# A change to a kernel

A Trainium2 kernel in raw Bass. Each change is traced through the code before it is run; then its result is given, and at the end why.

## The inputs

From the reference program:

~~~python
kernel_name = 'mk_hybrid_d2_jaxref_r8_68a1e7'
~~~

The reference program's inputs, by name, type and shape:

~~~text
L0_attn_a_x: float32 [2, 512, 256]
L0_attn_a_Wq: float32 [256, 2048]
L0_attn_a_Wk: float32 [256, 2048]
L0_attn_a_Wv: float32 [256, 2048]
L0_attn_a_Wo: float32 [2048, 256]
L0_attn_a_betas: float32 [1, 16, 1, 128]
L0_attn_b_Wq: float32 [256, 2048]
L0_attn_b_bq: float32 [2048]
L0_attn_b_Wk: float32 [256, 2048]
L0_attn_b_bk: float32 [2048]
L0_attn_b_Wv: float32 [256, 2048]
L0_attn_b_bv: float32 [2048]
L0_attn_b_Wo: float32 [2048, 256]
L0_attn_b_bo: float32 [256]
L0_ffn_gate_w: float32 [8, 256]
L0_ffn_shared_gate_w: float32 [1, 256]
L0_ffn_shared_gate_up_w: float32 [1408, 256]
L0_ffn_shared_down_w: float32 [256, 704]
L0_ffn_w13: float32 [8, 352, 256]
L0_ffn_w2: float32 [8, 256, 176]
L1_attn_a_Wq: float32 [256, 256]
L1_attn_a_bq: float32 [256]
L1_attn_a_Wk: float32 [64, 256]
L1_attn_a_bk: float32 [64]
L1_attn_a_Wv: float32 [64, 256]
L1_attn_a_bv: float32 [64]
L1_attn_a_Wo: float32 [256, 256]
L1_attn_a_bo: float32 [256]
L1_attn_b_Wq: float32 [256, 256]
L1_attn_b_Wk: float32 [256, 64]
L1_attn_b_Wv: float32 [256, 64]
L1_attn_b_Wout: float32 [256, 256]
L1_ffn_gate_w: float32 [8, 256]
L1_ffn_w1: float32 [8, 256, 352]
L1_ffn_w2: float32 [8, 176, 256]
L1_ffn_sw1: float32 [176, 256]
L1_ffn_sw2: float32 [176, 256]
L1_ffn_sw3: float32 [256, 176]
~~~

## The kernel

This version passes the check below. Parts that the changes do not touch are left out, as marked.

~~~python
import itertools
from contextlib import ExitStack
import concourse.bass as bass
from concourse import mybir
ALU = mybir.AluOpType
ACT = mybir.ActivationFunctionType
AX = mybir.AxisListType
F32 = mybir.dt.float32
F32R = mybir.dt.float32r
BF16 = mybir.dt.bfloat16
U32 = mybir.dt.uint32
P = 128
B, S, D = 2, 512, 256
TOK = B * S
NT = TOK // P
TB = S // P
DC = D // P
HALF = 512
NHALF = TOK // HALF
LN_EPS = 1e-5
NEG = -1e30
N_EXP, TOP_K, INTER = 8, 2, 176
# ... lines 23 to 26 left out
FFN_COLS = W_DOWN + D
def f32(ap):
    return ap.bitcast(F32)
# ... lines 30 to 33 left out
        self.engine, self.sem, self.n = engine, sem, 0
# ... lines 35 to 38 left out
def product(pe, out, stationary, moving, first, last):
    (sh, sl), (mh, ml) = stationary, moving
    pe.matmul(out, sh, mh, start=first, stop=False, skip_group_check=True)
    pe.matmul(out, sh, ml, start=False, stop=False, skip_group_check=True)
    return pe.matmul(out, sl, mh, start=False, stop=last, skip_group_check=True)
# ... lines 44 to 55 left out
    def __init__(self, nc, ctx, sem, name, res, banks, xn=None):
        sb = lambda what, shape: ctx.enter_context(nc.sbuf_tensor(f"{name}_{what}", shape, F32))
        self.res, self.banks = res, banks
# ... lines 59 to 63 left out
        self.normed, self.turned = sem("ln_normed"), sem("ln_turned")
# ... lines 65 to 110 left out
def ffn_stage(nc, name, res, weights, gate_w, owner_is_gated, renormalise):
    n_chunks = weights.shape[0]
    with ExitStack() as ctx:
        sem = ctx.enter_context(Semaphores(nc, name))
        sb = lambda what, shape, dt=F32: ctx.enter_context(nc.sbuf_tensor(f"{name}_{what}", shape, dt))
        banks = [ctx.enter_context(nc.psum_tensor(f"{name}_bank{i}", [P, HALF], F32)) for i in range(8)]
        acc = banks[:4]
        gate_bank = (banks[4], banks[6])
        up_bank = (banks[5], banks[7])
        norm = Norm(nc, ctx, sem, f"{name}_ln", res, [b[:] for b in banks[4:8]])
        w_raw = sb("w_raw", [P, 2, FFN_COLS])
        w_hi, w_lo = sb("w_hi", [P, 2, FFN_COLS], F32R), sb("w_lo", [P, 2, FFN_COLS], F32R)
# ... lines 123 to 125 left out
        probs, row_max, row_sum = sb("probs", [P, NT, N_EXP]), sb("row_max", [P, NT]), sb("row_sum", [P, NT])
# ... lines 127 to 136 left out
        w_loaded = [sem("w_loaded0"), sem("w_loaded1")]
        w_hi_done = [sem("w_hi_done0"), sem("w_hi_done1")]
# ... lines 139 to 143 left out
        exp_done, step = sem("exp_done"), sem("vector_step")
# ... lines 145 to 163 left out
            def split(parity, k, columns, done):
                raw = w_raw[:, parity, columns]
                pool.tensor_tensor(w_hi[:, parity, columns], raw, res.zero[:].broadcast_to(raw.shape),
                                   ALU.add).then_inc(w_hi_done[parity], 1)
                pool.wait_ge(w_hi_done[parity], k)
                pool.tensor_tensor(w_lo[:, parity, columns], raw, f32(w_hi[:, parity, columns]),
                                   ALU.subtract).then_inc(done[parity], 1)
# ... lines 171 to 352 left out
HEADS, DH = 16, 128
GROUP = 4
GROUPS = HEADS // GROUP
WIDE = GROUP * DH
UNIT_OF_ROW = (0, 0, 1, 2)
UNIT_ROWS = ((0, 1), (2,), (3,))
ROW_AT = (0, P, 0, 0)
def wide_stage(nc, name, res, t):
    scale = 1.0 / DH ** 0.5
    with ExitStack() as ctx:
        sem = ctx.enter_context(Semaphores(nc, name))
        sb = lambda what, shape, dt=F32: ctx.enter_context(nc.sbuf_tensor(f"{name}_{what}", shape, dt))
        banks = [ctx.enter_context(nc.psum_tensor(f"{name}_bank{i}", [P, HALF], F32)) for i in range(8)]
        acc, s_bank, t_bank, o_bank, fill_bank = banks[:2], banks[2:4], banks[4:6], banks[6], banks[7]
        ring = (*s_bank, *t_bank)
        norm = Norm(nc, ctx, sem, f"{name}_ln", res, [b[:] for b in ring])
        scratch = sb("scratch", [P, 2 * TB, HALF])
        wq_raw = scratch[:].rearrange("p (c a) n -> p c (a n)", c=DC)
        probs = scratch[:].rearrange("p (u r) n -> p u r n", u=2)
        probs_t = sb("probs_t", [P, TB, HALF])
        wq_hi, wq_lo = sb("wq_hi", [P, DC, HEADS * DH], F32R), sb("wq_lo", [P, DC, HEADS * DH], F32R)
        w_raw = sb("w_raw", [P, 3, DC * WIDE])
        w_hi, w_lo = sb("w_hi", [P, 3, DC * WIDE], F32R), sb("w_lo", [P, 3, DC * WIDE], F32R)
        bq, bk, bv = sb("bq", [P, HEADS]), sb("bk", [P, GROUP]), sb("bv", [P, WIDE])
        bo = sb("bo", [P, D])
        q, k, v = sb("q", [P, B, GROUP * S]), sb("k", [P, B, GROUP, S]), sb("v", [P, B, TB, WIDE])
        neg_max, row_sum = sb("neg_max", [P, 4 * GROUP]), sb("row_sum", [P, 4 * GROUP])
        o_hi, o_lo = sb("o_hi", [P, S], F32R), sb("o_lo", [P, S], F32R)
        wq_loaded, wq_hi_done, wq_split = sem("wq_loaded"), sem("wq_hi_done"), sem("wq_split")
        w_loaded = [sem(f"w_loaded{p}") for p in "kvo"]
        w_hi_done = sem("w_hi_done")
        w_split = [sem(f"w_split{p}") for p in "kvo"]
        bias_loaded, bk_loaded, bv_loaded, bq_scaled = sem("bias_loaded"), sem("bk_loaded"), sem("bv_loaded"), sem("bq_scaled")
        k_ready, v_ready, q_ready = sem("k_ready"), sem("v_ready"), sem("q_ready")
        k_done, v_done, q_done = sem("k_done"), sem("v_done"), sem("q_done")
        scores_ready, max_done, exp_done, inverse_done, probs_done = (
            sem("scores_ready"), sem("max_done"), sem("exp_done"), sem("inverse_done"), sem("probs_done"))
        turned, probs_t_done = sem("turned"), sem("probs_t_done")
        o_ready, o_hi_done, o_lo_done, out_done = sem("o_ready"), sem("o_hi_done"), sem("o_lo_done"), sem("out_done")
        bo_added, acc_read = sem("bo_added"), sem("acc_read")
# ... lines 393 to 399 left out
        def units(engine, unit):
            with engine.Fori(0, GROUPS - 1) as i:
                for b in range(B):
                    unit(i, b, True)
            for b in range(B):
                unit(GROUPS - 1, b, b == 0)
# ... lines 406 to 431 left out
            def split(i):
                for p, used in enumerate((k_ready, v_ready, out_done)):
                    pool.wait_ge(used, B * GROUP * i)
                    pool.wait_ge(w_loaded[p], 16 * i + 16)
                    pool.tensor_tensor(w_hi[:, p, :], w_raw[:, p, :], res.zero[:].broadcast_to([P, DC * WIDE]),
                                       ALU.add).then_inc(w_hi_done, 1)
                    pool.wait_ge(w_hi_done, 3 * i + p + 1)
                    pool.tensor_tensor(w_lo[:, p, :], w_raw[:, p, :], f32(w_hi[:, p, :]),
                                       ALU.subtract).then_inc(w_split[p], 1)
# ... lines 441 to 483 left out
            def scores(b, h, n, u):
                if u == 2:
                    pe.wait_ge(exp_done, 4 * n + 2)
                for r in UNIT_ROWS[u]:
                    to = score_bank(h, r)
                    pe.matmul(to, q[:, b, h * S + r * P:h * S + (r + 1) * P], k[:, b, h, 0:(r + 1) * P],
                              start=r == UNIT_ROWS[u][0], stop=False, skip_group_check=True)
                    last = pe.matmul(to[:, r * P:(r + 1) * P], res.ident_bf[:], res.causal[:],
                                     start=False, stop=True, skip_group_check=True)
                last.then_inc(scores_ready, 1)
            def turn(h, n, u):
                if u == 2:
                    pe.wait_ge(probs_t_done, 3 * n + 1)
                for r in UNIT_ROWS[u]:
                    pe.wait_ge(probs_done, 4 * n + r + 1)
                    for j in range(r + 1):
                        at = ROW_AT[r] + j * P
                        last = pe.transpose(turned_bank(h, u)[:, at:at + P], probs[:, h % 2, r, j * P:(j + 1) * P], res.ident[:])
                last.then_inc(turned, 1)
            def attend(b, h, n):
                pe.wait_ge(probs_t_done, 3 * n + 3)
                for j in range(TB):
                    last = pe.matmul(o_bank[:, j * P:S], v[:, b, j, h * DH:(h + 1) * DH], probs_t[:, j, j * P:S],
                                     start=j == 0, stop=j == TB - 1, skip_group_check=True)
                last.then_inc(o_ready, 1)
            def project_out(h, n):
                pe.wait_ge(o_lo_done, n + 1)
                for j in range(TB):
                    at = slice(j * P, (j + 1) * P)
                    last = product(pe, acc[j // 2][:, j % 2 * D:(j % 2 + 1) * D], (o_hi[:, at], o_lo[:, at]),
                                   (w_hi[:, 2, h * D:(h + 1) * D], w_lo[:, 2, h * D:(h + 1) * D]), h == 0 and j % 2 == 0,
                                   h == GROUP - 1)
                last.then_inc(out_done, 1)
# ... lines 517 to 561 left out
        def _(act):
# ... lines 563 to 568 left out
            def exponentials(h, n, u):
                for r in UNIT_ROWS[u]:
                    act.wait_ge(max_done, 4 * n + max(r, 1) + 1)
                    act.activation(probs[:, h % 2, r, 0:(r + 1) * P], score_bank(h, r), ACT.Exp,
                                   bias=neg_max[:, 4 * h + r:4 * h + r + 1],
                                   accum_out=row_sum[:, 4 * h + r:4 * h + r + 1]).then_inc(exp_done, 1)
            def turned_back(h, n, u):
                act.wait_ge(turned, 3 * n + u + 1)
                for r in UNIT_ROWS[u]:
                    from_ = turned_bank(h, u)[:, ROW_AT[r]:ROW_AT[r] + (r + 1) * P].rearrange("p (j q) -> p j q", q=P)
                    last = act.activation(probs_t[:, 0:r + 1, r * P:(r + 1) * P], from_, ACT.Copy)
                last.then_inc(probs_t_done, 1)
            def unit(i, b, more):
                U = B * i + b
                for h in range(GROUP):
# ... lines 584 to 600 left out
                    act.wait_ge(o_ready, n + 1)
                    act.activation(o_hi[:], o_bank[:], ACT.Copy).then_inc(o_hi_done, 1)
                    next_fill()
                    if follows:
                        exponentials(*after, 2)
# ... lines 606 to 609 left out
            act.wait_ge(wq_split, 1)
            for u in range(3):
                exponentials(0, 0, u)
            units(act, unit)
        @block.vector
        def _(dve):
            norm.vector(dve)
            dve.wait_ge(wq_hi_done, 1)
            dve.tensor_tensor(wq_lo[:], wq_raw, f32(wq_hi[:]), ALU.subtract).then_inc(wq_split, 1)
            dve.wait_ge(bias_loaded, 32)
            dve.tensor_scalar(bq[:], bq[:], scale, None, ALU.mult).then_inc(bq_scaled, 1)
            dve.wait_ge(bq_scaled, 1)
            def evacuated(U, i, b, kind, f, bank):
                if kind == "q":
                    dve.wait_ge(q_ready, 4 * U + f + 1)
                    to = q[:, b, :].rearrange("p (t s) -> p s t", s=HEADS)[:, 4 * f:4 * f + 4, :]
                    dve.scalar_tensor_tensor(to, bank[:].rearrange("p (s t) -> p s t", s=4), scale,
                                             spread(bq[:, 4 * f:4 * f + 4], P), ALU.mult, ALU.add).then_inc(q_done, 1)
                if kind == "v":
                    if f == 0:
                        dve.wait_ge(bv_loaded, 16 * i + 16)
                    dve.wait_ge(v_ready, TB * U + f + 1)
                    dve.tensor_tensor(v[:, b, f, :], bank[:], bv[:], ALU.add).then_inc(v_done, 1)
            def row_max(h, n, u):
                dve.wait_ge(scores_ready, 3 * n + u + 1)
                for r in UNIT_ROWS[u]:
                    dve.tensor_reduce(neg_max[:, 4 * h + r:4 * h + r + 1], score_bank(h, r), AX.X, ALU.max,
                                      negate=True).then_inc(max_done, 1)
            def normalise(h, n, u):
                for r in UNIT_ROWS[u]:
                    one = row_sum[:, 4 * h + r:4 * h + r + 1]
                    dve.wait_ge(exp_done, 4 * n + r + 1)
                    dve.reciprocal(one, one).then_inc(inverse_done, 1)
                    dve.wait_ge(inverse_done, 4 * n + r + 1)
                    mine = probs[:, h % 2, r, 0:(r + 1) * P]
                    dve.tensor_scalar(mine, mine, one, None, ALU.mult).then_inc(probs_done, 1)
            def add_to_stream(U, b):
                dve.wait_ge(out_done, GROUP * (U + 1))
                for a in range(2):
                    two = res.x[:, b * TB + 2 * a:b * TB + 2 * a + 2, :]
                    dve.tensor_tensor(two, acc[a][:].rearrange("p (t d) -> p t d", d=D), two, ALU.add).then_inc(acc_read, 1)
            def unit(i, b, more):
                U = B * i + b
                for h in range(GROUP):
                    n = GROUP * U + h
                    after, follows = ((h + 1) % GROUP, n + 1), more or h + 1 < GROUP
                    fills = fills_of_step(i, b, h) if more else iter(())
                    next_fill = lambda: [evacuated(*x, fill_bank) for x in itertools.islice(fills, 1)]
                    if follows:
                        row_max(*after, 0)
                        row_max(*after, 1)
                        normalise(*after, 0)
                        normalise(*after, 1)
                    next_fill()
                    dve.wait_ge(o_hi_done, n + 1)
                    dve.tensor_tensor(o_lo[:], o_bank[:], f32(o_hi[:]), ALU.subtract).then_inc(o_lo_done, 1)
                    next_fill()
                    if follows:
                        row_max(*after, 2)
                        normalise(*after, 2)
                    next_fill()
                add_to_stream(U, b)
            for g, (kind, f) in enumerate(FILLS):
                evacuated(0, 0, 0, kind, f, ring[g % 4])
            for u in range(3):
                row_max(0, 0, u)
            for u in range(3):
                normalise(0, 0, u)
            dve.wait_ge(bo_added, 1)
            units(dve, unit)
Q_HEADS, KV_HEADS, HD = 16, 4, 16
PER_KV = Q_HEADS // KV_HEADS
SLOT = P // KV_HEADS
GQ_COLS = DC * P + D
GK_COLS = 2 * DC * P
def causal_gqa_stage(nc, name, res, t):
    with ExitStack() as ctx:
        sem = ctx.enter_context(Semaphores(nc, name))
        sb = lambda what, shape, dt=F32: ctx.enter_context(nc.sbuf_tensor(f"{name}_{what}", shape, dt))
        banks = [ctx.enter_context(nc.psum_tensor(f"{name}_bank{i}", [P, HALF], F32)) for i in range(8)]
        acc, s_bank, t_bank, o_bank = banks[:2], banks[2:5], banks[5:7], banks[7]
        norm = Norm(nc, ctx, sem, f"{name}_ln", res, [b[:] for b in banks[2:6]])
        kv_raw = sb("kv_raw", [P, GK_COLS])
        kv_hi, kv_lo = sb("kv_hi", [P, GK_COLS], F32R), sb("kv_lo", [P, GK_COLS], F32R)
        w_raw = sb("w_raw", [P, GQ_COLS])
        w_hi, w_lo = sb("w_hi", [P, GQ_COLS], F32R), sb("w_lo", [P, GQ_COLS], F32R)
        turn_q, turn_k = sb("turn_q", [P, S]), sb("turn_k", [P, S])
        bq, bk, bv, bo = sb("bq", [P, PER_KV]), sb("bk", [P, 1]), sb("bv", [P, P]), sb("bo", [P, D])
# ... lines 698 to 704 stand in the diff
        o_hi, o_lo = sb("o_hi", [P, S], F32R), sb("o_lo", [P, S], F32R)
        loaded, kv_hi_done, kv_split = sem("loaded"), sem("kv_hi_done"), sem("kv_split")
        w_loaded, w_hi_done, wq_split, wo_split = sem("w_loaded"), sem("w_hi_done"), sem("wq_split"), sem("wo_split")
        k_ready, k_done, k_cleared, k_hi_done, k_lo_done = (
            sem("k_ready"), sem("k_done"), sem("k_cleared"), sem("k_hi_done"), sem("k_lo_done"))
        v_ready, v_done = sem("v_ready"), sem("v_done")
        q_ready, q_done, q_hi_done, q_lo_done = sem("q_ready"), sem("q_done"), sem("q_hi_done"), sem("q_lo_done")
        scores_ready, max_done, exp_done, inverse_done, probs_done = (
            sem("scores_ready"), sem("max_done"), sem("exp_done"), sem("inverse_done"), sem("probs_done"))
# ... lines 714 to 726 stand in the diff
            sp.dma_start(kv_raw[:], t["wc_kv"]).then_inc(loaded, 16)
            for to, src in ((bq, "bc_q"), (bk, "bc_k"), (turn_q, "turn_q"), (turn_k, "turn_k")):
# ... lines 729 to 738 stand in the diff
            pool.memset(f32(k_lo[:]), 0.0).then_inc(k_cleared, 1)
            def split(raw, hi, lo, hi_done, value, done):
                pool.tensor_tensor(hi, raw, res.zero[:].broadcast_to(raw.shape), ALU.add).then_inc(hi_done, 1)
                pool.wait_ge(hi_done, value)
                pool.tensor_tensor(lo, raw, f32(hi), ALU.subtract).then_inc(done, 1)
            pool.wait_ge(loaded, 16 * 7)
# ... lines 745 to 758 stand in the diff
            pe.wait_ge(norm.lo_done, NHALF * DC)
            pe.wait_ge(kv_split, 1)
            pair = lambda hi, lo, *at: (hi[(slice(None), *at)], lo[(slice(None), *at)])
            for b in range(B):
                for c in range(DC):
                    last = product(pe, banks[2 + b][:], pair(kv_hi, kv_lo, slice(c * P, (c + 1) * P)),
                                   pair(res.xh, res.xl, c, slice(b * S, (b + 1) * S)), c == 0, c == DC - 1)
                last.then_inc(k_ready, 1)
            for h in range(NHALF):
                for j in range(TB):
                    for c in range(DC):
                        at = slice((h * TB + j) * P, (h * TB + j + 1) * P)
                        last = product(pe, banks[4 + h][:, j * P:(j + 1) * P], pair(res.xh, res.xl, c, at),
# ... lines 772 to 846 stand in the diff
            act.wait_ge(k_cleared, 2)
            for b in range(B):
                act.wait_ge(k_done, b + 1)
# ... lines 850 to 887 stand in the diff
            dve.wait_ge(loaded, 16 * 7)
            for b in range(B):
                dve.wait_ge(k_ready, b + 1)
                dve.scalar_tensor_tensor(k[:, b * S:(b + 1) * S], banks[2 + b][:], bk[:, 0:1], turn_k[:],
                                         ALU.add, ALU.mult).then_inc(k_done, 1)
            for h in range(NHALF):
                dve.wait_ge(v_ready, h + 1)
# ... lines 895 to 947 stand in the diff
    with ExitStack() as ctx:
        sem = ctx.enter_context(Semaphores(nc, name))
        sb = lambda what, shape, dt=F32: ctx.enter_context(nc.sbuf_tensor(f"{name}_{what}", shape, dt))
        banks = [ctx.enter_context(nc.psum_tensor(f"{name}_bank{i}", [P, HALF], F32)) for i in range(8)]
        acc, s_bank, o_bank, sum_bank = banks[:2], banks[2:6], banks[6], banks[7]
        norm = Norm(nc, ctx, sem, f"{name}_ln", res, [b[:] for b in s_bank])
        kv_raw = sb("kv_raw", [P, GK_COLS])
        kv_hi, kv_lo = sb("kv_hi", [P, GK_COLS], F32R), sb("kv_lo", [P, GK_COLS], F32R)
        w_raw = sb("w_raw", [P, PER_KV, GQ_COLS])
        w_hi, w_lo = sb("w_hi", [P, PER_KV, GQ_COLS], F32R), sb("w_lo", [P, PER_KV, GQ_COLS], F32R)
        cos, sin = sb("cos", [P, S]), sb("sin", [P, S])
        half_turn, sum_sel, bv = sb("half_turn", [P, P]), sb("sum_sel", [P, P]), sb("bv", [P, P])
        ones = sb("ones", [P, 2])
        raw = sb("raw", [P, 2, S])
        square = sb("square", [P, 2, S])
        square_sums = sb("square_sums", [P, NT, 2])
        power, rms = sb("power", [P, 2 * NT]), sb("rms", [P, 2, NT])
# ... lines 965 to 967 left out
        k_hi, k_lo = sb("k_hi", [P, KV_HEADS, TOK], F32R), sb("k_lo", [P, KV_HEADS, TOK], F32R)
        q_hi, q_lo = sb("q_hi", [P, S], F32R), sb("q_lo", [P, S], F32R)
        v = sb("v", [P, NT, P])
        exps = sb("exps", [P, 2, KV_HEADS, S])
        o_raw, o = sb("o_raw", [P, S]), sb("o", [P, S])
        o_hi, o_lo = sb("o_hi", [P, S], F32R), sb("o_lo", [P, S], F32R)
        loaded, kv_hi_done, kv_split, w_hi_done, w_split = (
            sem("loaded"), sem("kv_hi_done"), sem("kv_split"), sem("w_hi_done"), sem("w_split"))
# ... lines 976 to 978 left out
        v_ready, v_done, sums_read, rms_step, rms_done = (
            sem("v_ready"), sem("v_done"), sem("sums_read"), sem("rms_step"), sem("rms_done"))
        rms_spread, rms_applied, half_turned, half_read, cos_part, part_done = (
            sem("rms_spread"), sem("rms_applied"), sem("half_turned"), sem("half_read"), sem("cos_part"), sem("part_done"))
        k_hi_done, k_lo_done, q_hi_done, q_lo_done = sem("k_hi_done"), sem("k_lo_done"), sem("q_hi_done"), sem("q_lo_done")
        scores_ready, exp_done, o_ready, o_copied, sum_spread, inverse_done, o_done = (
            sem("scores_ready"), sem("exp_done"), sem("o_ready"), sem("o_copied"), sem("sum_spread"),
            sem("inverse_done"), sem("o_done"))
        o_hi_done, o_lo_done, out_done, acc_read = sem("o_hi_done"), sem("o_lo_done"), sem("out_done"), sem("acc_read")
        pair = lambda hi, lo, *at: (hi[(slice(None), *at)], lo[(slice(None), *at)])
# ... lines 989 to 992 left out
        def _(sp):
            sp.dma_start(kv_raw[:], t["wd_kv"]).then_inc(loaded, 16)
            sp.dma_start(w_raw[:], t["wd_q"].rearrange("c p n -> p c n")).then_inc(loaded, 16)
            for to, src in ((cos, "cos"), (sin, "sin"), (half_turn, "half_turn"), (sum_sel, "sum_sel")):
                sp.dma_start(to[:], t[src]).then_inc(loaded, 16)
            sp.dma_start(bv[:], t["v_ones"].partition_broadcast(P)).then_inc(loaded, 16)
        @block.gpsimd
        def _(pool):
            pool.memset(power[:], -0.5).then_inc(rms_step, 1)
            pool.memset(ones[:], 1.0).then_inc(k_cleared, 1)
            pool.memset(f32(k_hi[:]), 0.0).then_inc(k_cleared, 1)
            pool.memset(f32(k_lo[:]), 0.0).then_inc(k_cleared, 1)
            norm.gpsimd(pool)
            pool.wait_ge(sums_read, 2)
            pool.tensor_scalar(rms[:, 0, :], square_sums[:, :, 0], 1.0 / (Q_HEADS * HD), RMS_EPS, ALU.mult, ALU.add).then_inc(rms_step, 1)
            pool.tensor_scalar(rms[:, 1, :], square_sums[:, :, 1], 1.0 / (KV_HEADS * HD), RMS_EPS, ALU.mult, ALU.add).then_inc(rms_step, 1)
# ... lines 1009 to 1012 left out
            pool.tensor_scalar(rms[:, 0, :], rms[:, 0, :], HD ** -0.5, None, ALU.mult).then_inc(rms_done, 1)
        @block.tensor
        def _(pe):
            norm.tensor(pe)
            pe.wait_ge(norm.lo_done, NHALF * DC)
# ... lines 1018 to 1020 left out
            def sum_squares(m):
                b, f = fills[m]
                pe.wait_ge(fill_squared, m + 1)
                for j in range(TB):
                    at = 2 * ((b * TB + j) * 2 + (f == PER_KV))
                    last = pe.matmul(sum_bank[:, at:at + 2], square[:, m % 2, j * P:(j + 1) * P], ones[:],
                                     start=m == 0 and j == 0, stop=f >= PER_KV - 1, skip_group_check=True)
                last.then_inc(fill_summed, 1)
            for m, (b, f) in enumerate(fills):
                if m >= 4:
                    pe.wait_ge(fill_squared, m - 3)
                for c in range(DC):
                    at = slice(c * P, (c + 1) * P)
                    w = pair(w_hi, w_lo, f, at) if f < PER_KV else pair(kv_hi, kv_lo, at)
                    last = product(pe, s_bank[m % 4][:], w, pair(res.xh, res.xl, c, batch(b)), c == 0, c == DC - 1)
# ... lines 1036 to 1039 left out
            for h in range(NHALF):
                for j in range(TB):
                    for c in range(DC):
                        at = slice((h * TB + j) * P, (h * TB + j + 1) * P)
                        last = product(pe, acc[h][:, j * P:(j + 1) * P], pair(res.xh, res.xl, c, at),
                                       pair(kv_hi, kv_lo, slice((DC + c) * P, (DC + c + 1) * P)),
# ... lines 1046 to 1065 left out
            def clear():
                for bank in acc:
                    pe.matmul(bank[:], res.zeros[:, 0:P], res.zeros[:], start=True, stop=False, skip_group_check=True)
            def attend(b, G, step, j):
                pe.wait_ge(exp_done, 16 * G + 4 * (j + 1))
                if j == 0:
                    pe.wait_ge(o_copied, G)
                for g in range(KV_HEADS):
                    slot = slice(g * SLOT, (g + 1) * SLOT)
                    last = pe.matmul(o_bank[slot, :], v[:, b * TB + j, slot], exps[:, j % 2, g, :],
                                     start=j == 0, stop=j == TB - 1, skip_group_check=True)
                last.then_inc(o_ready, 1)
            def finish(c_static_unused, G):
                pe.wait_ge(o_copied, G + 1)
                pe.wait_ge(o_done, G)
                pe.matmul(sum_bank[:], sum_sel[:], o_raw[:], start=True, stop=True,
                          skip_group_check=True).then_inc(sum_spread, 1)
            def project_out(c, G):
                pe.wait_ge(o_lo_done, G + 1)
                for j in range(TB):
                    wo = (w_hi[:, c, DC * P:GQ_COLS], w_lo[:, c, DC * P:GQ_COLS])
                    last = product(pe, acc[j // 2][:, j % 2 * D:(j % 2 + 1) * D], pair(o_hi, o_lo, slice(j * P, (j + 1) * P)),
                                   wo, False, True)
                last.then_inc(out_done, 1)
            def scores(b, G, j):
                for g in range(KV_HEADS):
                    pe.wait_ge(exp_done, 16 * G + 4 * j + g - 3 if j else 16 * G)
                    product(pe, s_bank[g][:], pair(k_hi, k_lo, g, slice(b * S + j * P, b * S + (j + 1) * P)),
                            pair(q_hi, q_lo, slice(None)), True, True).then_inc(scores_ready, 1)
# ... lines 1095 to 1193 left out
            def split_q(b, c, G):
                dve.wait_ge(q_hi_done, G + 1)
                dve.tensor_tensor(q_lo[:], qk[:, bass.ds(c, 1), batch(b)].rearrange("p a n -> p (a n)"), f32(q_hi[:]),
                                  ALU.subtract).then_inc(q_lo_done, 1)
# ... lines 1198 to 1217 left out
SEG = 64
PAIRS = S // (2 * SEG)
SEGS = S // SEG
CHAINS = B * GROUP
RUN = HEADS
RUNS = S // RUN
MZ = DH + 2
def recurrent_stage(nc, name, res, t):
    scale = 1.0 / DH ** 0.5
    with ExitStack() as ctx:
        sem = ctx.enter_context(Semaphores(nc, name))
        sb = lambda what, shape, dt=F32: ctx.enter_context(nc.sbuf_tensor(f"{name}_{what}", shape, dt))
        memory_bank = [ctx.enter_context(nc.psum_tensor(f"{name}_memory{b}", [P, 2, HALF], F32)) for b in range(B)]
        work = [ctx.enter_context(nc.psum_tensor(f"{name}_work{i}", [P, HALF], F32)) for i in range(4)]
# ... lines 1232 to 1234 left out
        norm = Norm(nc, ctx, sem, f"{name}_ln", res, [w[:] for w in work],
                    read_nat[:].rearrange("p a b n -> p (a b n)")[:, 0:NT * D].rearrange("p (t d) -> p t d", d=D))
        w_raw = sb("w_raw", [P, 3, DC * WIDE])
        w_hi, w_lo = sb("w_hi", [P, 3, DC * WIDE], F32R), sb("w_lo", [P, 3, DC * WIDE], F32R)
# ... lines 1239 to 1247 left out
        probs, probs_t = sb("probs", [P, 2, TB, P]), sb("probs_t", [P, TB, P])
        neg_max, row_sum = sb("neg_max", [P, 2, TB]), sb("row_sum", [P, 2, TB])
        o_hi, o_lo = sb("o_hi", [P, 2, GROUP, CHAINS * RUNS], F32R), sb("o_lo", [P, 2, GROUP, CHAINS * RUNS], F32R)
        gate = sb("gate", [P, HEADS])
        neg_gate, rest_gate = sb("neg_gate", [P, GROUP]), sb("rest_gate", [P, GROUP])
        w_loaded = [sem(f"w_loaded{i}") for i in range(3)]
        w_split = [sem(f"w_split{i}") for i in range(3)]
        x_reloaded, x_stored, x_back = sem("x_reloaded"), sem("x_stored"), sem("x_back")
        w_hi_done, betas_loaded, gate_step, gates_done, mask_step = (
            sem("w_hi_done"), sem("betas_loaded"), sem("gate_step"), sem("gates_done"), sem("mask_step"))
        k_ready, q_ready, kq_copied, kq_read, clipped, sigma_in_order, sigma_done = (
            sem("k_ready"), sem("q_ready"), sem("kq_copied"), sem("kq_read"), sem("clipped"),
            sem("sigma_in_order"), sem("sigma_done"))
        v_ready, v_done, sigma_turned, sigma_k_done = sem("v_ready"), sem("v_done"), sem("sigma_turned"), sem("sigma_k_done")
        delta_set, memory_done, retrieved_ready, inverse_done, delta_done, read_done, update_ready = (
            sem("delta_set"), sem("memory_done"), sem("retrieved_ready"), sem("inverse_done"), sem("delta_done"),
            sem("read_done"), sem("update_ready"))
        scores_ready, max_raw, max_done, exp_done, sum_inverse, probs_done = (
            sem("scores_ready"), sem("max_raw"), sem("max_done"), sem("exp_done"), sem("sum_inverse"), sem("probs_done"))
        turned, probs_t_done, dot_ready, dot_done = sem("turned"), sem("probs_t_done"), sem("dot_ready"), sem("dot_done")
        read_turned, att_done, o_hi_done, o_lo_done, out_done, x_added = (
            sem("read_turned"), sem("att_done"), sem("o_hi_done"), sem("o_lo_done"), sem("out_done"), sem("x_added"))
# ... lines 1270 to 1397 left out
            def scores(G, m):
                if m >= 2:
                    pe.wait_ge(exp_done, TB * CHAINS * G + TB * (m - 1))
                for j in range(TB):
                    at, to = slice(j * P, (j + 1) * P), work[m % 2][:, j * P:(j + 1) * P]
                    pe.matmul(to, q[:, m, at], k[:, m, at], start=j == 0, stop=False, skip_group_check=True)
                    last = pe.matmul(to, res.ident_bf[:], seg_mask[:], start=False, stop=True, skip_group_check=True)
                last.then_inc(scores_ready, 1)
# ... lines 1406 to 1474 left out
            def exponentials(G, m):
                act.wait_ge(max_done, CHAINS * G + m + 1)
                act.wait_ge(turned, CHAINS * G + max(m - 1, 0))
                for j in range(TB):
                    act.activation(probs[:, m % 2, j, :], work[m % 2][:, j * P:(j + 1) * P], ACT.Exp, scale=scale,
                                   bias=neg_max[:, m % 2, j:j + 1],
                                   accum_out=row_sum[:, m % 2, j:j + 1]).then_inc(exp_done, 1)
# ... lines 1482 to 1560 left out
            def normalise(G, m):
                dve.wait_ge(exp_done, TB * CHAINS * G + TB * (m + 1))
                dve.reciprocal(row_sum[:, m % 2, :], row_sum[:, m % 2, :]).then_inc(sum_inverse, 1)
                dve.wait_ge(sum_inverse, CHAINS * G + m + 1)
                dve.tensor_tensor(probs[:, m % 2, :, :], probs[:, m % 2, :, :], spread(row_sum[:, m % 2, :], P),
                                  ALU.mult).then_inc(probs_done, 1)
# ... lines 1567 to 1613 left out
        sb = lambda what, shape, dt=F32: ctx.enter_context(nc.sbuf_tensor(what, shape, dt))
        self.x = sb("x", [P, NT, D])
        self.xh, self.xl = sb("xn_t_hi", [P, DC, TOK], F32R), sb("xn_t_lo", [P, DC, TOK], F32R)
# ... lines 1617 to 1622 left out
def load_stage(nc, res, x, consts):
    with ExitStack() as ctx:
        loaded = ctx.enter_context(nc.semaphore("start_loaded"))
# ... lines 1626 to 1775 left out
~~~

## The check

Each version is built for the chip and then run in the instruction-level simulator with its race detector on. The run must end, and the outputs must be finite and agree with the reference within bounds. A version can fail by a data race, a semaphore race, a deadlock, NaN or inf, wrong values, a read of memory that it has not written, or a refusal by the build. The simulator fills memory that was never written with NaN and refuses most reads of bytes that still belong to an earlier tile. The race detector takes semaphore waits and drains, with what follows from them, as order. Queue order serves between TensorE's matmuls and transposes, except in the row-tile case below; on another engine it does not order a compute instruction's write after an earlier compute instruction's read, whatever the distance. It also counts as data races, when nothing orders them, two engines on one PSUM bank and 32-partition quadrant, reads included; two matmuls from different row tiles of one tiling mode into one bank and quadrant; and two Pool instructions in which different Q7 cores both read or both write the same 16 partitions, the cores being counted from each operand's start partition. A wait on an engine's compute instruction covers its earlier compute instructions. Most reads of SBUF or PSUM bytes last written under another tensor's name are refused, padding included.

## Change 1, to the kernel above

~~~diff
--- before.py
+++ after.py
@@ -698,7 +698,7 @@
         k = sb("k", [P, TOK])
         k_hi, k_lo = sb("k_hi", [P, KV_HEADS, TOK], F32R), sb("k_lo", [P, KV_HEADS, TOK], F32R)
         v = sb("v", [P, NT, P])
-        q, q_hi, q_lo = sb("q", [P, S]), sb("q_hi", [P, S], F32R), sb("q_lo", [P, S], F32R)
+        q, q_hi, q_lo = sb("q", [P, S]), sb("q_hi", [P, B, S], F32R), sb("q_lo", [P, B, S], F32R)
         probs = sb("probs", [P, 2, TB, S])
         probs_t = sb("probs_t", [P, KV_HEADS, TB, S])
         neg_max, row_sum = sb("neg_max", [P, 4 * KV_HEADS]), sb("row_sum", [P, 4 * KV_HEADS])
@@ -714,13 +714,15 @@
         turned, probs_t_done = sem("turned"), sem("probs_t_done")
         o_ready, o_hi_done, o_lo_done, out_done, acc_read = (
             sem("o_ready"), sem("o_hi_done"), sem("o_lo_done"), sem("out_done"), sem("acc_read"))
-        def groups(engine, body, after_batch=None):
+        bo_added = sem("bo_added")
+        def units(engine, unit):
+            with engine.Fori(0, PER_KV - 1) as c:
+                for b in range(B):
+                    unit(c, b, True)
             for b in range(B):
-                with engine.Fori(0, PER_KV - 1) as c:
-                    body(b, c, c + b * PER_KV, b)
-                body(b, PER_KV - 1, (b + 1) * PER_KV - 1, b + 1)
-                if after_batch:
-                    after_batch(b)
+                unit(PER_KV - 1, b, b == 0)
+        def next_heads(b, g, more):
+            return [(b, g + 1)] if g + 1 < KV_HEADS else [(1 - b, 0)] if more else []
         block = ctx.enter_context(nc.Block())
         @block.sync
         def _(sp):
@@ -729,10 +731,9 @@
                 sp.dma_start(to[:], t[src]).then_inc(loaded, 16)
             for to, src in ((bv, "bc_v"), (bo, "bc_o")):
                 sp.dma_start(to[:], t[src].partition_broadcast(P)).then_inc(loaded, 16)
-            for b in range(B):
-                with sp.Fori(0, PER_KV) as c:
-                    sp.wait_ge(wo_split, b * PER_KV + c)
-                    sp.dma_start(w_raw[:], t["wc_q"][bass.ds(c, 1), :, :].rearrange("a p n -> (a p) n")).then_inc(w_loaded, 16)
+            with sp.Fori(0, PER_KV) as c:
+                sp.wait_ge(wo_split, c)
+                sp.dma_start(w_raw[:], t["wc_q"][bass.ds(c, 1), :, :].rearrange("a p n -> (a p) n")).then_inc(w_loaded, 16)
         @block.gpsimd
         def _(pool):
             pool.memset(f32(k_hi[:]), 0.0).then_inc(k_cleared, 1)
@@ -745,14 +746,17 @@
             split(kv_raw[:], kv_hi[:], kv_lo[:], kv_hi_done, 1, kv_split)
             norm.gpsimd(pool)
             wq, wo = slice(0, DC * P), slice(DC * P, GQ_COLS)
-            for b in range(B):
-                with pool.Fori(0, PER_KV) as c:
-                    G = b * PER_KV + c
-                    pool.wait_ge(q_ready, G)
-                    pool.wait_ge(w_loaded, 16 * G + 16)
-                    split(w_raw[:, wq], w_hi[:, wq], w_lo[:, wq], w_hi_done, 2 * G + 1, wq_split)
-                    pool.wait_ge(out_done, G)
-                    split(w_raw[:, wo], w_hi[:, wo], w_lo[:, wo], w_hi_done, 2 * G + 2, wo_split)
+            def split_chunk(c):
+                pool.wait_ge(q_ready, B * c)
+                pool.wait_ge(w_loaded, 16 * c + 16)
+                split(w_raw[:, wq], w_hi[:, wq], w_lo[:, wq], w_hi_done, 2 * c + 1, wq_split)
+                pool.wait_ge(out_done, B * c)
+                split(w_raw[:, wo], w_hi[:, wo], w_lo[:, wo], w_hi_done, 2 * c + 2, wo_split)
+            split_chunk(0)
+            pool.wait_ge(norm.normed, NT)
+            pool.tensor_tensor(res.x[:], res.x[:], bo[:].unsqueeze(1).broadcast_to([P, NT, D]), ALU.add).then_inc(bo_added, 1)
+            with pool.Fori(1, PER_KV) as c:
+                split_chunk(c)
         @block.tensor
         def _(pe):
             norm.tensor(pe)
@@ -772,75 +776,76 @@
                                        pair(kv_hi, kv_lo, slice((DC + c) * P, (DC + c + 1) * P)),
                                        j == 0 and c == 0, c == DC - 1)
                 last.then_inc(v_ready, 1)
-            def project_q(b, G):
-                pe.wait_ge(wq_split, G + 1)
-                pe.wait_ge(exp_done, 16 * G)
-                for c in range(DC):
-                    last = product(pe, s_bank[0][:], pair(w_hi, w_lo, slice(c * P, (c + 1) * P)),
-                                   pair(res.xh, res.xl, c, slice(b * S, (b + 1) * S)), c == 0, c == DC - 1)
+            def project_q(c, b):
+                U = B * c + b
+                pe.wait_ge(wq_split, c + 1)
+                for k in range(DC):
+                    last = product(pe, o_bank[:], pair(w_hi, w_lo, slice(k * P, (k + 1) * P)),
+                                   pair(res.xh, res.xl, k, slice(b * S, (b + 1) * S)), k == 0, k == DC - 1)
                 last.then_inc(q_ready, 1)
-            def scores(b, g, n):
-                pe.wait_ge(exp_done, 4 * n)
-                for unit in UNIT_ROWS:
-                    for r in unit:
-                        to = s_bank[UNIT_OF_ROW[r]][:, ROW_AT[r]:ROW_AT[r] + (r + 1) * P]
-                        product(pe, to, pair(q_hi, q_lo, slice(r * P, (r + 1) * P)),
-                                pair(k_hi, k_lo, g, slice(b * S, b * S + (r + 1) * P)), r == unit[0], False)
-                        last = pe.matmul(to[:, r * P:(r + 1) * P], res.ident_bf[:], res.causal[:],
-                                         start=False, stop=True, skip_group_check=True)
-                    last.then_inc(scores_ready, 1)
-            def turn(g, n):
-                for u, unit in enumerate(UNIT_ROWS):
-                    pe.wait_ge(probs_t_done, 3 * n + (u == 2))
-                    for r in unit:
-                        pe.wait_ge(probs_done, 4 * n + r + 1)
-                        for j in range(r + 1):
-                            at = ROW_AT[r] + j * P
-                            last = pe.transpose(t_bank[u % 2][:, at:at + P], probs[:, g % 2, r, j * P:(j + 1) * P],
-                                                res.ident[:])
-                    last.then_inc(turned, 1)
-            def attend(b, G):
-                pe.wait_ge(o_lo_done, G)
-                pe.wait_ge(probs_t_done, 12 * G + 12)
+            def scores(b, g, n, u):
+                for r in UNIT_ROWS[u]:
+                    to = s_bank[u][:, ROW_AT[r]:ROW_AT[r] + (r + 1) * P]
+                    product(pe, to, pair(q_hi, q_lo, b, slice(r * P, (r + 1) * P)),
+                            pair(k_hi, k_lo, g, slice(b * S, b * S + (r + 1) * P)), r == UNIT_ROWS[u][0], False)
+                    last = pe.matmul(to[:, r * P:(r + 1) * P], res.ident_bf[:], res.causal[:],
+                                     start=False, stop=True, skip_group_check=True)
+                last.then_inc(scores_ready, 1)
+            def turn(g, n, u):
+                if g or u == 2:
+                    pe.wait_ge(probs_t_done, 3 * n + u - 1)
+                for r in UNIT_ROWS[u]:
+                    pe.wait_ge(probs_done, 4 * n + r + 1)
+                    for j in range(r + 1):
+                        at = ROW_AT[r] + j * P
+                        last = pe.transpose(t_bank[(3 * g + u) % 2][:, at:at + P], probs[:, g % 2, r, j * P:(j + 1) * P],
+                                            res.ident[:])
+                last.then_inc(turned, 1)
+            def attend(b, U):
+                pe.wait_ge(probs_t_done, 12 * U + 12)
                 for j in range(TB):
                     for g in range(KV_HEADS):
                         slot = slice(g * SLOT, (g + 1) * SLOT)
                         last = pe.matmul(o_bank[slot, j * P:S], v[:, b * TB + j, slot], probs_t[:, g, j, j * P:S],
                                          start=j == 0, stop=j == TB - 1, skip_group_check=True)
                 last.then_inc(o_ready, 1)
-            def project_out(c, G):
-                pe.wait_ge(o_lo_done, G + 1)
-                pe.wait_ge(wo_split, G + 1)
+            def project_out(c, U):
+                pe.wait_ge(o_lo_done, U + 1)
+                pe.wait_ge(acc_read, 2 * U)
+                pe.wait_ge(wo_split, c + 1)
                 for j in range(TB):
                     last = product(pe, acc[j // 2][:, j % 2 * D:(j % 2 + 1) * D], pair(o_hi, o_lo, slice(j * P, (j + 1) * P)),
-                                   pair(w_hi, w_lo, slice(DC * P, GQ_COLS)), False, True)
+                                   pair(w_hi, w_lo, slice(DC * P, GQ_COLS)), j % 2 == 0, True)
                 last.then_inc(out_done, 1)
-            def clear(b):
-                for bank in acc:
-                    pe.matmul(bank[:], res.zeros[:, 0:P], res.zeros[:], start=True, stop=False, skip_group_check=True)
-            def body(b, c, G, next_b):
-                pe.wait_ge(q_lo_done, G + 1)
+            def unit(c, b, more):
+                U = B * c + b
                 for g in range(KV_HEADS):
-                    n = KV_HEADS * G + g
-                    scores(b, g, n)
-                    if g:
-                        turn(g - 1, n - 1)
-                if next_b < B:
-                    project_q(next_b, G + 1)
-                turn(KV_HEADS - 1, KV_HEADS * G + KV_HEADS - 1)
-                attend(b, G)
-                project_out(c, G)
-            def after_batch(b):
-                if b + 1 < B:
-                    pe.wait_ge(acc_read, 2 * (b + 1))
-                    clear(b + 1)
+                    n = KV_HEADS * U + g
+                    if g == 3 and more:
+                        pe.wait_ge(q_lo_done, U + 2)
+                    for u, read in enumerate((2, 3, 4)):
+                        turn(g, n, u)
+                        for b1, g1 in next_heads(b, g, more):
+                            pe.wait_ge(exp_done, 4 * n + read)
+                            scores(b1, g1, n + 1, u)
+                    if g == 0 and b == 1:
+                        project_out(c, U - 1)
+                    if g == 1 and more:
+                        if b == 0:
+                            pe.wait_ge(o_lo_done, U)
+                        project_q(c + b, 1 - b)
+                attend(b, U)
+                if b == 1 or not more:
+                    project_out(c, U)
             pe.wait_ge(k_done, B)
+            pe.wait_ge(v_done, NHALF)
             project_q(0, 0)
-            clear(0)
             pe.wait_ge(k_hi_done, B * KV_HEADS)
             pe.wait_ge(k_lo_done, B * KV_HEADS)
-            pe.wait_ge(v_done, NHALF)
-            groups(pe, body, after_batch)
+            pe.wait_ge(q_lo_done, 1)
+            for u in range(3):
+                scores(0, 0, 0, u)
+            units(pe, unit)
         @block.scalar
         def _(act):
             norm.scalar(act)
@@ -850,38 +855,40 @@
                 for g in range(KV_HEADS):
                     slot, at = slice(g * SLOT, (g + 1) * SLOT), slice(b * S, (b + 1) * S)
                     act.activation(k_hi[slot, g, at], k[slot, at], ACT.Copy).then_inc(k_hi_done, 1)
-            def split_q(G):
-                act.wait_ge(q_done, G + 1)
-                act.wait_ge(scores_ready, 12 * G)
-                act.activation(q_hi[:], q[:], ACT.Copy).then_inc(q_hi_done, 1)
-            def turned_back(g, n):
-                for u, unit in enumerate(UNIT_ROWS):
-                    act.wait_ge(turned, 3 * n + u + 1)
-                    for r in unit:
-                        from_ = t_bank[u % 2][:, ROW_AT[r]:ROW_AT[r] + (r + 1) * P].rearrange("p (j q) -> p j q", q=P)
-                        last = act.activation(probs_t[:, g, 0:r + 1, r * P:(r + 1) * P], from_, ACT.Copy)
-                    last.then_inc(probs_t_done, 1)
-            def body(b, c, G, next_b):
-                act.wait_ge(o_ready, G)
+            def split_q(b, U):
+                act.wait_ge(q_done, U + 1)
+                act.activation(q_hi[:, b, :], q[:], ACT.Copy).then_inc(q_hi_done, 1)
+            def exponentials(g, n, u):
+                for r in UNIT_ROWS[u]:
+                    act.wait_ge(max_done, 4 * n + max(r, 1) + 1)
+                    act.activation(probs[:, g % 2, r, 0:(r + 1) * P], s_bank[u][:, ROW_AT[r]:ROW_AT[r] + (r + 1) * P],
+                                   ACT.Exp, bias=neg_max[:, 4 * g + r:4 * g + r + 1],
+                                   accum_out=row_sum[:, 4 * g + r:4 * g + r + 1]).then_inc(exp_done, 1)
+            def turned_back(g, n, u):
+                act.wait_ge(turned, 3 * n + u + 1)
+                for r in UNIT_ROWS[u]:
+                    from_ = t_bank[(3 * g + u) % 2][:, ROW_AT[r]:ROW_AT[r] + (r + 1) * P].rearrange("p (j q) -> p j q", q=P)
+                    last = act.activation(probs_t[:, g, 0:r + 1, r * P:(r + 1) * P], from_, ACT.Copy)
+                last.then_inc(probs_t_done, 1)
+            def unit(c, b, more):
+                U = B * c + b
                 for g in range(KV_HEADS):
-                    n = KV_HEADS * G + g
-                    act.wait_ge(turned, 3 * n - 3 if g else 3 * n)
-                    for r in range(4):
-                        act.wait_ge(max_done, 4 * n + max(r, 1) + 1)
-                        act.activation(probs[:, g % 2, r, 0:(r + 1) * P],
-                                       s_bank[UNIT_OF_ROW[r]][:, ROW_AT[r]:ROW_AT[r] + (r + 1) * P], ACT.Exp,
-                                       bias=neg_max[:, 4 * g + r:4 * g + r + 1],
-                                       accum_out=row_sum[:, 4 * g + r:4 * g + r + 1]).then_inc(exp_done, 1)
-                    if g:
-                        turned_back(g - 1, n - 1)
-                if next_b < B:
-                    split_q(G + 1)
-                turned_back(KV_HEADS - 1, KV_HEADS * G + KV_HEADS - 1)
-                act.wait_ge(out_done, G)
-                act.wait_ge(o_ready, G + 1)
+                    n = KV_HEADS * U + g
+                    if g == 0:
+                        act.wait_ge(o_ready, U)
+                    if g == 2 and more:
+                        split_q(1 - b, U + 1)
+                    for u in range(3):
+                        turned_back(g, n, u)
+                        for b1, g1 in next_heads(b, g, more):
+                            exponentials(g1, n + 1, u)
+                act.wait_ge(o_ready, U + 1)
+                act.wait_ge(out_done, U)
                 act.activation(o_hi[:], o_bank[:], ACT.Copy).then_inc(o_hi_done, 1)
-            split_q(0)
-            groups(act, body)
+            split_q(0, 0)
+            for u in range(3):
+                exponentials(0, 0, u)
+            units(act, unit)
         @block.vector
         def _(dve):
             norm.vector(dve)
@@ -895,53 +902,71 @@
                 dve.tensor_tensor(v[:, h * TB:(h + 1) * TB, :], banks[4 + h][:].rearrange("p (j n) -> p j n", n=P),
                                   bv[:].unsqueeze(1).broadcast_to([P, TB, P]), ALU.add).then_inc(v_done, 1)
             dve.wait_ge(k_cleared, 2)
-            def rotate_q(c, G):
-                dve.wait_ge(q_ready, G + 1)
-                dve.wait_ge(q_hi_done, G)
-                dve.scalar_tensor_tensor(q[:], s_bank[0][:], bq[:, bass.ds(c, 1)], turn_q[:],
+            def rotate_q(c, b):
+                U = B * c + b
+                dve.wait_ge(q_ready, U + 1)
+                dve.wait_ge(q_hi_done, U)
+                dve.scalar_tensor_tensor(q[:], o_bank[:], bq[:, bass.ds(c, 1)], turn_q[:],
                                          ALU.add, ALU.mult).then_inc(q_done, 1)
-                dve.wait_ge(q_hi_done, G + 1)
-                dve.tensor_tensor(q_lo[:], q[:], f32(q_hi[:]), ALU.subtract).then_inc(q_lo_done, 1)
+            def low_q(b, U):
+                dve.wait_ge(q_hi_done, U + 1)
+                dve.tensor_tensor(q_lo[:, b, :], q[:], f32(q_hi[:, b, :]), ALU.subtract).then_inc(q_lo_done, 1)
             rotate_q(0, 0)
+            low_q(0, 0)
             for b in range(B):
                 for g in range(KV_HEADS):
                     slot, at = slice(g * SLOT, (g + 1) * SLOT), slice(b * S, (b + 1) * S)
                     dve.wait_ge(k_hi_done, b * KV_HEADS + g + 1)
                     dve.tensor_tensor(k_lo[slot, g, at], k[slot, at], f32(k_hi[slot, g, at]),
                                       ALU.subtract).then_inc(k_lo_done, 1)
-            def row_max(g, n, r):
-                dve.wait_ge(scores_ready, 3 * n + UNIT_OF_ROW[r] + 1)
-                dve.tensor_reduce(neg_max[:, 4 * g + r:4 * g + r + 1],
-                                  s_bank[UNIT_OF_ROW[r]][:, ROW_AT[r]:ROW_AT[r] + (r + 1) * P], AX.X, ALU.max,
-                                  negate=True).then_inc(max_done, 1)
-            def normalise(g, n, r):
-                one = row_sum[:, 4 * g + r:4 * g + r + 1]
-                dve.wait_ge(exp_done, 4 * n + r + 1)
-                dve.reciprocal(one, one).then_inc(inverse_done, 1)
-                dve.wait_ge(inverse_done, 4 * n + r + 1)
-                mine = probs[:, g % 2, r, 0:(r + 1) * P]
-                dve.tensor_scalar(mine, mine, one, None, ALU.mult).then_inc(probs_done, 1)
-            def body(b, c, G, next_b):
-                for g in range(KV_HEADS):
-                    n = KV_HEADS * G + g
-                    for r in range(4):
-                        row_max(g, n, r)
-                        if r >= 2:
-                            normalise(g, n, r - 2)
-                    normalise(g, n, 2)
-                    normalise(g, n, 3)
-                if next_b < B:
-                    rotate_q(c + 1 if next_b == b else 0, G + 1)
-                dve.wait_ge(o_hi_done, G + 1)
-                dve.tensor_tensor(o_lo[:], o_bank[:], f32(o_hi[:]), ALU.subtract).then_inc(o_lo_done, 1)
-            def after_batch(b):
-                dve.wait_ge(out_done, (b + 1) * PER_KV)
+            def row_max(g, n, u):
+                dve.wait_ge(scores_ready, 3 * n + u + 1)
+                for r in UNIT_ROWS[u]:
+                    dve.tensor_reduce(neg_max[:, 4 * g + r:4 * g + r + 1], s_bank[u][:, ROW_AT[r]:ROW_AT[r] + (r + 1) * P],
+                                      AX.X, ALU.max, negate=True).then_inc(max_done, 1)
+            def normalise(g, n, u):
+                for r in UNIT_ROWS[u]:
+                    one = row_sum[:, 4 * g + r:4 * g + r + 1]
+                    dve.wait_ge(exp_done, 4 * n + r + 1)
+                    dve.reciprocal(one, one).then_inc(inverse_done, 1)
+                    dve.wait_ge(inverse_done, 4 * n + r + 1)
+                    mine = probs[:, g % 2, r, 0:(r + 1) * P]
+                    dve.tensor_scalar(mine, mine, one, None, ALU.mult).then_inc(probs_done, 1)
+            def add_to_stream(b, U):
+                dve.wait_ge(out_done, U + 1)
                 for a in range(2):
                     two = res.x[:, b * TB + 2 * a:b * TB + 2 * a + 2, :]
                     dve.tensor_tensor(two, acc[a][:].rearrange("p (t d) -> p t d", d=D), two, ALU.add).then_inc(acc_read, 1)
-                    dve.wait_ge(acc_read, 2 * b + a + 1)
-                    dve.tensor_tensor(two, two, bo[:].unsqueeze(1).broadcast_to([P, 2, D]), ALU.add)
-            groups(dve, body, after_batch)
+            def unit(c, b, more):
+                U = B * c + b
+                for g in range(KV_HEADS):
+                    n = KV_HEADS * U + g
+                    following = next_heads(b, g, more)
+                    for b1, g1 in following:
+                        row_max(g1, n + 1, 0)
+                    normalise(g, n, 2)
+                    for b1, g1 in following:
+                        row_max(g1, n + 1, 1)
+                        normalise(g1, n + 1, 0)
+                        row_max(g1, n + 1, 2)
+                        normalise(g1, n + 1, 1)
+                    if g == 1:
+                        if b == 1:
+                            add_to_stream(0, U - 1)
+                        if more:
+                            rotate_q(c + b, 1 - b)
+                    if g == 2 and more:
+                        low_q(1 - b, U + 1)
+                dve.wait_ge(o_hi_done, U + 1)
+                dve.tensor_tensor(o_lo[:], o_bank[:], f32(o_hi[:]), ALU.subtract).then_inc(o_lo_done, 1)
+                if b == 1:
+                    add_to_stream(1, U)
+            for u in range(3):
+                row_max(0, 0, u)
+            for u in range(2):
+                normalise(0, 0, u)
+            dve.wait_ge(bo_added, 1)
+            units(dve, unit)
 RMS_EPS = 1e-6
 FILLS = PER_KV + 1
 def rms_gqa_stage(nc, name, res, t):
~~~

### Trace

1. The diff, hunk by hunk.
 - Tiles: `q_hi`, `q_lo` grow to `[P, B, S]`.
 - Loop: `groups` becomes `units` (chunk outer, batch inner, U = 2c+b, 0..7), with `next_heads` and the semaphore `bo_added`.
 - sp: `w_raw` is loaded 4 times instead of 8.
 - pool: `split_chunk` runs once per chunk; `bo` is added to `res.x`.
 - pe: q projection moves from `s_bank[0]` to `o_bank` (bank 7); scores and turns interleave by unit u; `t_bank[(3*g+u)%2]` (banks 5, 6); `acc` (banks 0, 1) restarts per unit, `clear` goes.
 - act: `exponentials`, `turned_back` and `split_q` are re-placed.
 - dve: `row_max`, `normalise`, `rotate_q`, `low_q` and `add_to_stream` are re-placed.

2. Size and operands. `q_hi` and `q_lo` grow 2 KiB each, 4 KiB per partition in all; the total cannot be formed from the printed lines. The Pool add takes SBUF operands only, so the no-PSUM rule holds.

3. Weights. sp iteration c waits `wo_split >= c`, reached after chunk c-1's last split read `w_raw`. `split_chunk(c)` waits `q_ready >= 2c`: both projections of chunk c-1 have read wq. It waits `out_done >= 2c` before rewriting wo. Increments: `w_hi_done` 2 per chunk, values 2c+1 and 2c+2. These close.

4. Does the wo split deadlock against PE? `project_out(c,U)` waits `wo_split >= c+1`. Split c+1 of wo waits `out_done >= 2c+2`, which comes after `project_out(c, 2c+1)` at the end of unit 2c+1. In unit 2c+1, g == 1, `project_q(c+1, 0)` waits `wq_split >= c+2`, which needs `q_ready >= 2c+2`: the projections U=0..2c+1, the last issued in unit 2c. Pool is in order: split wo of chunk c needs `out_done >= 2c`, met at the end of unit 2c-1. No cycle.

5. `bo` add. Pool waits `norm.normed >= NT`; the body of Norm is left out, so whether each increment covers a read of `res.x` is not shown. `bo` is in the seven loads (kv_raw, four, two = 7), waited by `loaded 16*7`. dve waits `bo_added >= 1` before any `add_to_stream`. The add follows `split_chunk(0)`, which waits nothing from dve beyond `norm` and `q_ready >= 0`. Closed.

6. Scores bank reuse. PE in unit (U,g), n: after `turn(g,n,u)`, wait `exp_done >= 4n+2`, `4n+3`, `4n+4` for u = 0, 1, 2, then overwrite `s_bank[u]`. Exps of n: rows 0, 1 (unit 0), row 2, row 3. So bank u's exponentials have finished. `row_max` reads of the bank precede: exp waits `max_done >= 4n+max(r,1)+1`, so rows 0 and 1 both wait for 4n+2. Closed. Two engines in one bank during unit 0: exp of row 0 waits both maxima. Closed.

7. turn: `t_bank` parity is (3g+u)%2; sequence per unit, 12 turns, index T = 3g+u, global 3n+u with 12U even, so parity alternates globally. Overwriting the bank needs the copy of turn index 3n+u-2, count 3n+u-1. The wait is issued for g>0 or u==2. For g=0, u=0 and 1, the previous turns are 12U-2 and 12U-1; PE passed `attend(U-1)`, waiting `probs_t_done >= 12U`. Closed.

8. `probs[:, g%2]`: exp of n+1 writes slot (g+1)%2, last read by turn of n-1. act's `turned_back(g,n,u)` waits `turned >= 3n+u+1`, which exceeds 3(n-1)+3. KV_HEADS is 4, so 1-b, g=0 follows g=3 with alternate parity. Closed. `normalise` of n-1 wrote it earlier; turn waited `probs_done`. Closed.

9. `neg_max[4g+r]`, `row_sum` columns: reused four heads later. `row_max` of n+1 writes columns whose exp was for n-3; dve waited `exp_done` through `normalise` of n-3. `row_sum` written by exp of n+1: last read by `normalise(n-3)`, ordered through `probs_done`, `turned`. Closed.

10. dve order. In unit n: `row_max(n+1,0)`, `normalise(n,2)`, `row_max(n+1,1)`, `normalise(n+1,0)`, `row_max(n+1,2)`, `normalise(n+1,1)`. `normalise(., 2)` covers row 3, `normalise(.,1)` row 2; inverse counts run in order 4n+r+1. Prologue: normalise 0, 1; unit 0 begins with `row_max(1,0)`, which waits `scores_ready >= 3*1+0+1 = 4`. PE issues that after `turn(0,0,0)` needing `probs_done` 2, given by the prologue, and `exp_done >= 2`. Good. `turn(n,2)` needs `probs_done` 4n+4 from `normalise(n,2)`, after `row_max(n+1,0)`; its scores come before. `scores(n+1,1)` needs `turn(n,1)`: row 2, done in the previous step. No cycle. act: `exponentials(n+1,0)` needs `max_done >= 4n+6`, both from `row_max(n+1,0)`. `turned_back(n,1)` needs turn(n,1). Fine. `scores(n+1,2)` needs exp 4n+4, performed on act in the preceding step. `normalise(n+1,0)` needs `exp_done >= 4n+6`, given by `exponentials(n+1,0)` after `turned_back(n,0)`. Good.

11. `o_bank`, the riskiest sharing. Unit U: `project_q` for U+1 at g == 1, then `rotate_q` reads it, `attend(U)` writes, act copies to `o_hi`, dve subtracts to `o_lo`. Before `project_q` in unit U the bank's last readers are the `o_hi` and `o_lo` of U-1. For b=0, PE waits `o_lo_done >= U`. For b=1, PE earlier issued `project_out(c, U-1)` at g == 0, waiting `o_lo_done >= U`. Both cover the last reads. `attend(U)` writes after `rotate_q` of U+1: at g == 3 PE waited `q_lo_done >= U+2`, and dve's `low_q` follows `rotate_q`. When not `more` (U=7) no projection occurs; `attend(7)` must follow the o reads of U=6: `project_out(c,6)` at g == 0, b == 1 waits `o_lo_done >= 7`. Closed. Four row-slot matmuls in `attend` use `o_bank[slot]`, quadrants distinct by column; operands unchanged.

12. Initial banks. `project_q(0,0)` writes bank 7, not among norm banks 2..5; bank 7 may hold an earlier stage's contents, but `start` is set on first. `scores(0,0,0,u)` write banks 2, 3, 4; bank 2, 3 hold k, read by dve with `k_done >= 2` waited; bank 4 and 5 v, `v_done >= 2` waited. `t_bank` 5 first written after. Closed.

13. q path. `rotate_q(c+b,1-b)` at unit U: new U' = 2(c+b)+1-b = U+1 for both b=0 (2c+1) and b=1 (2c+2). It waits `q_ready >= U+2` and `q_hi_done >= U+1`; the previous `low_q` on dve also read `q`. Was dve's earlier read of `q` complete before dve's rewrite? `low_q(U)` read `q`; the rewrite comes a unit later. Order: `low_q` increments `q_lo_done` U+1, PE waited it before `scores` of U; dve's `row_max` waits `scores_ready` on those. Closed.

14. `q_hi[:, 1-b]` rewrite by `split_q(1-b, U+1)` at g == 2 in unit U: last PE readers are scores of U-1, all issued before unit U. act waited `turned` of unit U, issued afterwards on PE; the wait covers earlier PE work. `q_lo` rewritten by `low_q(1-b)` at g == 2 after `q_hi_done >= U+2`, and dve waited `scores_ready` past U-1. The earlier dve read of `q_hi` in slot 1-b by `low_q(U-1)` precedes act through `q_done`. Closed.

15. Is there a deadlock at g == 2/3? PE at g == 1 issues `project_q` after all u of g 1. dve at g == 1 does `rotate_q` after its normalises for n+1. dve needs `scores(n+1,2)`, issued before. act does `split_q` at start of g == 2, needing `q_done`. dve's `rotate_q` needs exp of n+1 rows up to 2, done by act in g 1. Then `low_q` at dve end of g == 2. During g == 3 PE waits `q_lo_done >= U+2`, before `turn(3)`. dve's g == 2 work needs scores of g = 3, issued in PE's g == 2. Fine.

16. `add_to_stream(0,U-1)` at dve g == 1, b == 1 waits `out_done >= U`: `project_out(c,U-1)` issued at end of PE g == 0. That waits `acc_read >= 2(U-1)`, given by U-2's add at the end of dve unit U-2. `project_out(c,U)`, U odd, waits `acc_read >= 2U`: U-1's add at g == 1. For U=6: b=0, c=3, `more` true; U=7 not more, b == 1. All eight covered once: `unit(3,0,True)` and `unit(3,1,False)`. dve at U=7: b == 1, g == 1 add U=6; end add U=7. Closed.

17. act's `o_hi` rewrite waits `out_done >= U` while `o_ready >= U+1`. For unit U even, U=2: `out_done >= 2` comes from `project_out(0,1)` at the end of PE unit 1, fine. For U=1: `out_done >= 1` at g == 0. `o_lo` rewrite: dve waits `o_hi_done >= U+1`, which follows `out_done >= U`. dve's own earlier `o_hi` read precedes through `o_lo_done`, `out_done`. Closed.

18. `project_out` for U=2c, issued in unit 2c+1; `wo_split >= c+1` holds w for c. The `acc` start with `j % 2 == 0`: `product(..., first, last)` sets `start=first` on its first matmul. For j=0 the start clears bank 0's bits; j=1 columns D..2D have clear bits and overwrite, then accumulate. Same for bank 1. Good. The first `acc` writer in this stage is this one, after `acc_read >= 0`. Closed.

19. `probs_t` rewrite: act at g == 0 waits `o_ready >= U`, covering `attend(U-1)`'s reads. Is the upper part (columns before j*P) read? `attend` reads `j*P:S` only, and row r writes j ≤ r. Closed. act's final `exponentials` at g = 3 wrote the next head's probs before `o_ready`; no cycle, as `attend` needs only `probs_t_done`.

20. `res.x` race: the Pool add writes all of `res.x`; the dve adds follow `bo_added`. On dve, the second add of another unit on the same `two` occurs after `acc_read`→PE→`out_done` ordering: `project_out(U+1)` waits `acc_read >= 2U+2`. Closed. The Fori register `c + b` feeds `bass.ds(c,1)` with a sum, and at U=6 the values are c=3, b=0, so `bq[:,3]`; at c=2, b=1 it is 3. In range.

21. Forecast: no fault found. The riskiest new access is `project_q` into `o_bank`, closed by `pe.wait_ge(o_lo_done, U)` before it and `pe.wait_ge(q_lo_done, U + 2)` before `attend`. Residual risk lies in the unprinted Norm counts (`normed` against `NT`) and the 4 KiB of growth. The version should pass.

Verdict before the run: it passes the check (chance of passing: 82 in 100).

### Result

The version passed the check.

## Why change 1 passed

A near version failed with a data race:

~~~text
PsumBankConflict: PSUM bank conflict (core 0): PE WRITE(s4_bank6) and the earlier Activation READ(s4_bank6) both use PSUM bank 6, partitions 0-31, and nothing orders them: the earlier instruction is Activation instruction #1128 and engine PE is only synchronized with Activation instructions through #1126.
Prior Instruction I-7544 : ACT Activation wait:S[s4_turned]>=R[Activation_tmp_7541] out=[dt.float32@s4_probs_t_set+256:[[8192, 128], [512, 3], [1, 128]]] in=[dt.float32@s4_bank6_set:[[512, 128], [1, 384]], 0, 1, 0] func=ActivationFunctionType.Copy  update:S[s4_probs_t_done]++1
[cut]
~~~

From that version to this one:

~~~diff
--- before.py
+++ after.py
@@ -793,6 +793,6 @@
                 last.then_inc(scores_ready, 1)
             def turn(g, n, u):
-                if u == 2:
-                    pe.wait_ge(probs_t_done, 3 * n + 1)
+                if g or u == 2:
+                    pe.wait_ge(probs_t_done, 3 * n + u - 1)
                 for r in UNIT_ROWS[u]:
                     pe.wait_ge(probs_done, 4 * n + r + 1)
~~~

The tightest place is the pair of transpose banks. `t_bank[(3 * g + u) % 2]` alternates banks 5 and 6 on every turn, so turn 3n+u overwrites what turn 3n+u-2 left, and that copy must be finished: `probs_t_done` at 3n+u-1. The passing line waits for exactly this: `if g or u == 2: pe.wait_ge(probs_t_done, 3 * n + u - 1)`. For g = 0, u = 0 and 1 the wait is skipped, but `attend` of the unit before has waited `12 * U + 12`, which covers every earlier copy.

The near version waits only when u is 2. Its message shows an Activation Copy of 384 columns from `s4_bank6` to `s4_probs_t` at offset 256: row 2, u = 1, g = 0. The next writer of bank 6 is, likely, the turn with g = 1, u = 0. There PE has only `probs_done` at 4n+1, which reaches the Exp of row 0. On act's queue the two Exps of u = 0 come just before that Copy, so #1126 would be row 0's Exp and #1128 the Copy, which matches "only synchronized with Activation instructions through #1126". With the new line that turn waits for 3·1+0-1 = 2 copies, the second being this one.

The deciding rule, two engines on one bank and quadrant, stands in the message; the Trainium skill's PSUM page says the same of the chip.

The trace in hindsight. The forecast was right. Step 7 decided it: it derived the count 3n+u-1, saw that the wait is skipped for g = 0 and u below 2, and closed that with `attend`'s wait. The near version's message confirms this is the line that matters, though step 21 named the `o_bank` sharing as the riskiest access. Step 5 rested partly on left-out Norm lines (whether `normed` at NT covers the reads of `res.x`), and step 2 could not form the space total; the pass settles both for the build and simulator only. A run on the chip is not run.

To carry over. When a rotation of two PSUM banks is carried across heads, derive for each turn the count that covers the copy two turns back, and check it at the first turns of the next head, where a wait kept only for the last unit leaves a gap unless another wait of PE in between, such as `attend`'s, covers that copy.
